# Constant setup on the Pool engine in the Mamba phase: completion waits between memsets, and the constant count

A Trainium2 kernel in raw Bass, reviewed for correctness before it was run.

## The reference

~~~python
import numpy as np
import jax
import jax.numpy as jnp
def _softmax(x, axis=-1):
    return jax.nn.softmax(x, axis=axis)
def _gelu(x):
    return jax.nn.gelu(x, approximate=True)
def _silu(x):
    return jax.nn.silu(x)
def _sigmoid(x):
    return jax.nn.sigmoid(x)
def _layernorm(x, axis=-1, eps=1e-05):
    m = jnp.mean(x, axis=axis, keepdims=True)
    v = jnp.var(x, axis=axis, keepdims=True)
    return (x - m) / jnp.sqrt(v + eps)
def _scatter_add(tgt, idx, src, axis=0):
    return tgt.at[idx].add(src)
def _segment_sum(src, seg, n):
    return jax.ops.segment_sum(src, seg, n)
kernel_name = 'mk_seq_postln_d1_jaxref_r4_8a79c0'
def setup_inputs(seed: int=0):
    np.random.seed(seed)
    _w = jnp.asarray
    def _L0_attn_setup():
        import jax, jax.numpy as jnp
        import numpy as np
        from functools import partial
        B_, L_, H_, DIN_, K_, N_, R_ = (2, 512, 256, 512, 4, 16, 64)
        def _selective_scan(x, delta, A, Bm, Cm, D):
            dA = jnp.exp(jnp.einsum('bld,dn->bldn', delta, A))
            dBx = jnp.einsum('bld,bln->bldn', delta * x, Bm)
            b, l, d, n = dA.shape
            def step(z, inp):
                dA_t, dBx_t, c_t = inp
                z = dA_t * z + dBx_t
                y = jnp.einsum('bdn,bn->bd', z, c_t)
                return (z, y)
            z0 = jnp.zeros((b, d, n), x.dtype)
            _, ys = jax.lax.scan(step, z0, (jnp.moveaxis(dA, 1, 0), jnp.moveaxis(dBx, 1, 0), jnp.moveaxis(Cm, 1, 0)))
            y = jnp.moveaxis(ys, 0, 1)
            return y + x * D
        key = jax.random.key(seed)
        ks = jax.random.split(key, 9)
        s = lambda f: 1.0 / f ** 0.5
        A = jnp.tile(jnp.arange(1, N_ + 1, dtype=jnp.float32)[None, :], (DIN_, 1))
        return {'hidden_states': jax.random.normal(ks[0], (B_, L_, H_), jnp.float32), 'w_in': jax.random.normal(ks[1], (2 * DIN_, H_), jnp.float32) * s(H_), 'w_conv': jax.random.normal(ks[2], (DIN_, 1, K_), jnp.float32) * s(DIN_), 'w_xproj': jax.random.normal(ks[3], (R_ + 2 * N_, DIN_), jnp.float32) * s(DIN_), 'w_dt': jax.random.normal(ks[4], (DIN_, R_), jnp.float32) * s(R_), 'b_dt': jnp.zeros((DIN_,), jnp.float32), 'A_log': jnp.log(A), 'D': jnp.ones((DIN_,), jnp.float32), 'w_out': jax.random.normal(ks[5], (H_, DIN_), jnp.float32) * s(DIN_)}
    _L0_attn_in = _L0_attn_setup()
    def _L0_ffn_setup():
        import jax, jax.numpy as jnp
        import numpy as np
        NUM_HEADS = 16
        TOP_K = 2
        key = jax.random.key(seed)
        ks = jax.random.split(key, 5)
        B, S, D, E = (4, 512, 256, 8)
        scale = 0.02
        return {'x': jax.random.normal(ks[0], (B, S, D), dtype=jnp.float32), 'W_qkv': jax.random.normal(ks[1], (D, 3 * D), dtype=jnp.float32) * scale, 'b_qkv': jnp.zeros((3 * D,), dtype=jnp.float32), 'W_gate': jax.random.normal(ks[2], (D, E), dtype=jnp.float32) * scale, 'b_gate': jnp.zeros((E,), dtype=jnp.float32), 'W_experts': jax.random.normal(ks[3], (E, D, D), dtype=jnp.float32) * scale, 'b_experts': jnp.zeros((E, D), dtype=jnp.float32)}
    _L0_ffn_in = _L0_ffn_setup()
    _d = {'L0_attn_hidden_states': _L0_attn_in['hidden_states'], 'L0_attn_w_in': _L0_attn_in['w_in'], 'L0_attn_w_conv': _L0_attn_in['w_conv'], 'L0_attn_w_xproj': _L0_attn_in['w_xproj'], 'L0_attn_w_dt': _L0_attn_in['w_dt'], 'L0_attn_b_dt': _L0_attn_in['b_dt'], 'L0_attn_A_log': _L0_attn_in['A_log'], 'L0_attn_D': _L0_attn_in['D'], 'L0_attn_w_out': _L0_attn_in['w_out'], 'L0_ffn_W_qkv': _L0_ffn_in['W_qkv'], 'L0_ffn_b_qkv': _L0_ffn_in['b_qkv'], 'L0_ffn_W_gate': _L0_ffn_in['W_gate'], 'L0_ffn_b_gate': _L0_ffn_in['b_gate'], 'L0_ffn_W_experts': _L0_ffn_in['W_experts'], 'L0_ffn_b_experts': _L0_ffn_in['b_experts']}
    _x0 = _d['L0_attn_hidden_states']
    _d['L0_attn_hidden_states'] = jax.random.normal(jax.random.fold_in(jax.random.key(seed), 1), (8, 1024, 256), dtype=_x0.dtype)
    del _x0
    return _d
def reference(L0_attn_hidden_states, L0_attn_w_in, L0_attn_w_conv, L0_attn_w_xproj, L0_attn_w_dt, L0_attn_b_dt, L0_attn_A_log, L0_attn_D, L0_attn_w_out, L0_ffn_W_qkv, L0_ffn_b_qkv, L0_ffn_W_gate, L0_ffn_b_gate, L0_ffn_W_experts, L0_ffn_b_experts):
    def _L0_attn_ref(hidden_states, w_in, w_conv, w_xproj, w_dt, b_dt, A_log, D, w_out):
        import jax, jax.numpy as jnp
        import numpy as np
        from functools import partial
        B_, L_, H_, DIN_, K_, N_, R_ = (2, 512, 256, 512, 4, 16, 64)
        def _selective_scan(x, delta, A, Bm, Cm, D):
            dA = jnp.exp(jnp.einsum('bld,dn->bldn', delta, A))
            dBx = jnp.einsum('bld,bln->bldn', delta * x, Bm)
            b, l, d, n = dA.shape
            def step(z, inp):
                dA_t, dBx_t, c_t = inp
                z = dA_t * z + dBx_t
                y = jnp.einsum('bdn,bn->bd', z, c_t)
                return (z, y)
            z0 = jnp.zeros((b, d, n), x.dtype)
            _, ys = jax.lax.scan(step, z0, (jnp.moveaxis(dA, 1, 0), jnp.moveaxis(dBx, 1, 0), jnp.moveaxis(Cm, 1, 0)))
            y = jnp.moveaxis(ys, 0, 1)
            return y + x * D
        b, l, h = hidden_states.shape
        d_in, n = A_log.shape
        hs_res = hidden_states @ w_in.T
        hs, res = (hs_res[..., :d_in], hs_res[..., d_in:])
        xc = jnp.moveaxis(hs, 1, 2)
        xc = jax.lax.conv_general_dilated(xc, w_conv, window_strides=(1,), padding=[(K_ - 1, 0)], dimension_numbers=('NCH', 'OIH', 'NCH'), feature_group_count=d_in)
        hs = jax.nn.silu(jnp.moveaxis(xc, 1, 2))
        A = -jnp.exp(A_log)
        x_dbl = hs @ w_xproj.T
        dt, Bm, Cm = (x_dbl[..., :R_], x_dbl[..., R_:R_ + n], x_dbl[..., R_ + n:])
        delta = jax.nn.softplus(dt @ w_dt.T + b_dt)
        y = _selective_scan(hs, delta, A, Bm, Cm, D)
        y = y * jax.nn.silu(res)
        return y @ w_out.T
    def _L0_ffn_ref(x, W_qkv, b_qkv, W_gate, b_gate, W_experts, b_experts):
        import jax, jax.numpy as jnp
        import numpy as np
        NUM_HEADS = 16
        TOP_K = 2
        B, S, D = x.shape
        H = NUM_HEADS
        hd = D // H
        E = W_gate.shape[-1]
        qkv = (x @ W_qkv + b_qkv).reshape(B, S, 3, H, hd)
        q, k, v = (qkv[:, :, 0], qkv[:, :, 1], qkv[:, :, 2])
        attn = jnp.einsum('bqhd,bkhd->bhqk', q, k) / jnp.sqrt(jnp.asarray(hd, x.dtype))
        attn = jax.nn.softmax(attn, axis=-1)
        attn_out = jnp.einsum('bhqk,bkhd->bqhd', attn, v).reshape(B, S, D)
        gate = jax.nn.softmax(x @ W_gate + b_gate, axis=-1)
        top_g, top_i = jax.lax.top_k(gate, TOP_K)
        combine = jnp.sum(jax.nn.one_hot(top_i, E, dtype=x.dtype) * top_g[..., None], axis=2)
        expert_out = jnp.einsum('bsd,edf->bsef', x, W_experts) + b_experts
        moe_out = jnp.einsum('bsef,bse->bsf', expert_out, combine)
        return attn_out + moe_out
    x = L0_attn_hidden_states
    x = _layernorm(x + _L0_attn_ref(x, L0_attn_w_in, L0_attn_w_conv, L0_attn_w_xproj, L0_attn_w_dt, L0_attn_b_dt, L0_attn_A_log, L0_attn_D, L0_attn_w_out), axis=-1)
    x = _layernorm(x + _L0_ffn_ref(x, L0_ffn_W_qkv, L0_ffn_b_qkv, L0_ffn_W_gate, L0_ffn_b_gate, L0_ffn_W_experts, L0_ffn_b_experts), axis=-1)
    return x
_drawn_inputs = setup_inputs
def setup_inputs(seed=0):
    import zlib
    import numpy as np
    out = dict(_drawn_inputs(seed))
    spreads = {'L0_attn_b_dt': (0.0, 2.0),
     'L0_attn_D': (1.0, 0.6),
     'L0_ffn_b_qkv': (0.0, 0.1),
     'L0_ffn_b_gate': (0.0, 0.1),
     'L0_ffn_b_experts': (0.0, 0.329)}
    factors = {'L0_attn_w_xproj': 8.0,
     'L0_attn_w_dt': 8.0,
     'L0_attn_A_log': 28.819,
     'L0_ffn_W_qkv': 5.679}
    for name, (base, spread) in spreads.items():
        noise = np.random.default_rng([zlib.crc32(name.encode()), seed]).standard_normal(out[name].shape)
        drawn = base * np.exp(spread * noise) if base else spread * noise
        out[name] = jnp.asarray(drawn.astype(out[name].dtype))
    for name, factor in factors.items():
        out[name] = (out[name] * factor).astype(out[name].dtype)
    return out
~~~

## The kernel before

This version failed with a data race:

~~~text
RaceCondition: Serialization hazard (Pool instruction with Q7 core 4 writing SBUF partitions 64-79 then Pool instruction with Q7 core 0 writing SBUF partitions 64-79): the earlier instruction is Pool instruction #6 and engine Pool is only synchronized with Pool instructions through #4 when the current instruction issues; two Q7 cores both reading, or both writing, the same 16 SBUF partitions at the same time can corrupt data and hang the Pool engine (seen on trn2 hardware). Make the Pool engine wait for the earlier instruction's completion before it issues the current one.
Earlier instruction:
I-462 :  PL Memset out=[dt.float32@eps_col1_set:[[1, 128], [1, 1]]] mode=Const constant=925353388  update:S[constants_ready1]++1
Current instruction:
I-463 :  PL Memset out=[dt.float32@w_dt_set+32768:[[512, 32], [1, 512]]] mode=Const constant=0 
~~~

Parts that the change does not touch are left out, as marked.

~~~python
from contextlib import ExitStack
import concourse.bass as bass
from concourse import mybir
F32 = mybir.dt.float32
BF16 = mybir.dt.bfloat16
F32R = mybir.dt.float32r
ALU = mybir.AluOpType
ACT = mybir.ActivationFunctionType
AX = mybir.AxisListType
P = 128
NB = 8
T = 1024
TT = T // P
H = 256
KH = H // P
DIN = 512
M = DIN // P
NS = 16
R = 64
KC = 4
PAD = KC - 1
HALF = 512
HEADS = 16
HD = H // HEADS
E = 8
QR = 6 * HD
QPART = (0, 0, 1, 1, 0, 2)
KPART = (0, 1, 0, 1, 2, 0)
QM = QR + 3
XD = R + 2 * NS
QD = 32
QN = 4
NG = 4
NI = 8
TB = 64
ZR = 8
AR = 4
SZ = 4
VC = 32
EPS = 1e-5
def ds(start, n):
    return bass.ds(start, n)
def layer_norm_stats(dve, stats, ln, chain, value):
    mean_e, mean_o, dev_e, dev_o = (stats[:, :, i] for i in (1, 4, 2, 5))
    dve.tensor_tensor(ln[:, 0, :], mean_e, mean_o, ALU.add).then_inc(chain, 1)
    dve.tensor_tensor(ln[:, 2, :], mean_e, mean_o, ALU.subtract).then_inc(chain, 1)
    dve.tensor_tensor(ln[:, 1, :], dev_e, dev_o, ALU.add).then_inc(chain, 1)
    dve.wait_ge(chain, value(3))
    dve.scalar_tensor_tensor(out=ln[:, 2, :], in0=ln[:, 2, :], scalar=0.25, in1=ln[:, 2, :],
                             op0=ALU.mult, op1=ALU.mult).then_inc(chain, 1)
    dve.tensor_scalar(ln[:, 0, :], ln[:, 0, :], -0.5, None, ALU.mult).then_inc(chain, 1)
    dve.wait_ge(chain, value(4))
    return dve.scalar_tensor_tensor(out=ln[:, 1, :], in0=ln[:, 1, :], scalar=1.0 / H, in1=ln[:, 2, :],
                                    op0=ALU.mult, op1=ALU.add)
def mamba_phase(nc, d):
    with ExitStack() as ctx:
        def sb(name, shape, dt=F32):
            return ctx.enter_context(nc.sbuf_tensor(name, shape, dt))
        def sem(name):
            return ctx.enter_context(nc.semaphore(name))
        ps = ctx.enter_context(nc.psum_tensor("ps1", [P, 8, HALF], F32))
        def pair(i):
            return ps[:, 2 * i:2 * i + 2, :].rearrange("p a b -> p (a b)")
        w_res = sb("w_res", [P, KH, DIN])
        w_io = sb("w_io", [P, KH * DIN])
        w_xp = sb("w_xp", [P, M, XD])
        w_dt = sb("w_dt", [XD + 1, DIN])
        w_conv = sb("w_conv", [P, M, KC])
        d_col = sb("d_col", [P, M])
        a_rep = sb("a_rep", [P, M, QN, NG])
        ident = sb("ident1", [P, P])
        eye = sb("eye", [P, TB])
        sum_q = sb("sum_q", [P, QD])
        d_diag = sb("d_diag", [P, M, P])
        one_col = sb("one_col1", [P, 1])
        eps_col = sb("eps_col1", [P, 1])
        xT = sb("xT", [P, KH, T])
        x_nat = sb("x_nat", [P, TT, H])
        hs = sb("hs", [P, M, T])
        s_res = sb("s_res", [P, M, T])
        x_dbl = sb("x_dbl", [XD + 1, T])
        b_t = sb("b_t", [P, NI, NS])
        sp_e = sb("sp_e", [P, T])
        sp_w = sb("sp_w", [P, T])
        a_raw = sp_e[:, 0:QN * M * NS].rearrange("p (j m n) -> p j m n", j=QN, m=M)
        delta = sb("delta", [P, T])
        u_t = sb("u_t", [P, NI, DIN])
        diag = sb("diag", [P, NI, NS, TB])
        c_rep = sb("c_rep", [P, NG, T])
        rep = sb("rep", [P, QN, T])
        dA = sb("dA", [P, AR, T])
        z = sb("z", [P, ZR, T])
        stats = sb("stats1", [P, TT, 6])
        ln = sb("ln1", [P, 3, TT])
        rstd = sb("rstd1", [P, TT])
        yg = s_res
        h_raw, tap_t = z[:, 0, :], z[:, 1, :]
        w_hs = w_io[:, :].rearrange("p (k n) -> p k n", k=KH)
        w_out = w_io[:, :].rearrange("p (m n) -> p m n", m=M)
        s_w = sem("weights_loaded1")
        s_const = sem("constants_ready1")
        s_a = sem("a_exp_done")
        s_wh = sem("w_hs_loaded")
        s_wo = sem("w_out_loaded")
        s_xt = sem("xT_loaded")
        s_xn = sem("x_loaded")
        s_ih = sem("hs_proj_done")
        s_ir = sem("res_proj_done")
        s_sr = sem("res_silu_done")
        s_he = sem("h_raw_taken")
        s_cv = sem("conv_step")
        s_cvd = sem("conv_done")
        s_cvp = sem("conv_step_pool")
        s_cvpd = sem("conv_done_pool")
        s_hs = sem("hs_done")
        s_xp = sem("x_proj_done")
        s_xd = sem("x_dbl_taken")
        s_bt = sem("b_turned")
        s_bte = sem("b_t_taken")
        s_dg = sem("diag_done")
        s_dt = sem("dt_proj_done")
        s_abs = sem("abs_done")
        s_exp = sem("exp_done")
        s_one = sem("one_plus_exp_done")
        s_ln = sem("log_done")
        s_spc = sem("softplus_step")
        s_dl = sem("delta_done")
        s_u = sem("u_done")
        s_tr = sem("u_turned")
        s_ut = sem("u_t_taken")
        s_cw = sem("c_written")
        s_cr = tuple(sem(f"c_rep_loaded{g}") for g in range(NG))
        s_rep = tuple(sem(f"delta_rep_loaded{j}") for j in range(QN))
        s_da = sem("dA_ready")
        s_dbx = sem("dBx_ready")
        s_free = sem("dBx_pair_free")
        s_dls = sem("delta_seen")
        s_z = sem("z_ready")
        s_zc = sem("zC_ready")
        s_y = sem("zC_added")
        s_yg = sem("y_gated")
        s_o = sem("out_proj_done")
        s_r = sem("residual_added")
        s_lns = sem("ln1_step")
        s_ve = sem("mean_var_done")
        s_lv = sem("log_var_done")
        s_rs = sem("rstd_done")
        s_xc = sem("x1_centred")
        s_x1 = sem("x1_done")
        s_st = sem("x1_stored")
        block = ctx.enter_context(nc.Block())
        U = M * NG * QN
        CONSTS = 3 + M
        WEIGHTS = 16 * (4 + 4 + 2 + 4 + 1 + 16)
        X_ORDER = (0, 2, 3, 1)
        Y, IN, XP = 0, 1, 3
        POOL_M = 1
        @block.sync
        def _(sp):
            def load_xT(b):
                sp.dma_start(xT[:, :, :], d["xT"][ds(b, 1)].rearrange("o (k p) t -> p (o k) t", p=P)).then_inc(s_xt, 16)
            def load_x(b):
                sp.dma_start(x_nat[:, :, :], d["x"][ds(b, 1)].rearrange("o (t p) h -> p (o t) h", p=P)).then_inc(s_xn, 16)
            def store_x1(b):
                sp.wait_ge(s_x1, (b + 1) * TT)
                sp.dma_start(d["x1"][ds(b, 1)].rearrange("o (t p) h -> p (o t) h", p=P), x_nat[:, :, :]).then_inc(s_st, 16)
            def load_rep(b, m):
                sp.wait_ge(s_dl, b * M + (m + 1))
                sp.sem_inc(s_dls, 1)
                for j in range(QN):
                    sp.wait_ge(s_da, b * U + (m * 16 + j - 4 + 1 + AR))
                    for q in range(4):
                        sp.dma_start(rep[q * QD:(q + 1) * QD, j, :], delta[j * QD:(j + 1) * QD, :]).then_inc(s_rep[j], 16)
            def load_w_hs():
                sp.dma_start(w_hs, d["w_in"][:, 0:DIN].rearrange("(k p) n -> p k n", p=P)).then_inc(s_wh, 16)
            def prologue(c):
                sp.wait_ge(s_xd, c + 1)
                sp.dma_start(d["c"][ds(c, 1)].rearrange("o n t -> (o n) t"), x_dbl[R + NS:R + 2 * NS, :]).then_inc(s_cw, 16)
                sp.wait_ge(s_cw, (c + 1) * 16)
                sp.wait_ge(s_zc, c * U + 1)
                for g in range(NG):
                    for q in range(4):
                        n = g * 4 + q
                        sp.dma_start(c_rep[q * QD:(q + 1) * QD, g, :],
                                     d["c"][ds(c, 1), n, :].broadcast_to([QD, T])).then_inc(s_cr[g], 16)
                load_rep(c, 0)
                sp.dma_start(w_out, d["w_out"].rearrange("(k p) n -> p k n", p=P)).then_inc(s_wo, 16)
            def units(b, more):
                load_rep(b, 1)
                if more:
                    sp.wait_ge(s_o, (b + 1) * 4)
                    load_w_hs()
                store_x1(b)
                sp.wait_ge(s_st, (b + 1) * 16)
                load_x(b)
                load_rep(b, 2)
                load_rep(b, 3)
                if more:
                    sp.wait_ge(s_ir, (b + 1) * M)
                    load_xT(b + 1)
            load_xT(0)
            load_w_hs()
            sp.dma_start(w_res[:, :, :], d["w_in"][:, DIN:2 * DIN].rearrange("(k p) n -> p k n", p=P)).then_inc(s_w, 16)
            sp.dma_start(w_xp[:, :, :], d["w_xp"].rearrange("(k p) n -> p k n", p=P)).then_inc(s_w, 16)
            sp.dma_start(w_conv[:, :, :], d["w_conv"]).then_inc(s_w, 16)
            sp.dma_start(d_col[:, :], d["d"]).then_inc(s_w, 16)
            for q in range(4):
                sp.dma_start(sum_q[q * QD:(q + 1) * QD, :], d["ident"][0:QD, 0:QD]).then_inc(s_w, 16)
            for r in range(2):
                sp.dma_start(eye[r * TB:(r + 1) * TB, :], d["ident"][0:TB, 0:TB]).then_inc(s_w, 16)
            sp.dma_start(ident[:, :], d["ident"]).then_inc(s_w, 16)
            for q in range(4):
                for j in range(QN):
                    sp.dma_start(a_raw[q * QD:(q + 1) * QD, j, :, :], d["a_log"][j * QD:(j + 1) * QD, :, :]).then_inc(s_w, 16)
            sp.wait_ge(s_const, 3)
            sp.dma_start(w_dt[0:R, :], d["w_dt"]).then_inc(s_w, 16)
            for m in range(M):
                sp.dma_start(w_dt[XD:XD + 1, m * P:(m + 1) * P], d["b_dt"][:, m:m + 1].rearrange("p o -> o p"),
                             allow_slow_non_contiguous=True).then_inc(s_w, 16)
            load_x(0)
            prologue(0)
            with sp.Fori(0, NB - 1) as b:
                units(b, True)
                prologue(b + 1)
            units(NB - 1, False)
            store_x1(NB)
            sp.wait_ge(s_st, (NB + 1) * 16)
        @block.gpsimd
        def _(pool):
            pool.sem_inc(s_zc, 1)
            pool.memset(one_col[:, :], 1.0).then_inc(s_const, 1)
            pool.memset(eps_col[:, :], EPS).then_inc(s_const, 1)
            pool.memset(w_dt[R:XD, :], 0.0)
            pool.memset(x_dbl[XD:XD + 1, :], 1.0)
            pool.memset(s_res[:, :, :], 0.0).then_inc(s_const, 1)
            pool.wait_ge(s_w, WEIGHTS)
            for m in range(M):
                pool.tensor_scalar(d_diag[:, m, :], ident[:, :], d_col[:, m:m + 1], None, ALU.mult).then_inc(s_const, 1)
            def conv(c):
                m = POOL_M
                at = c * (2 * KC - 3)
                pool.wait_ge(s_he, c + 1)
                pool.wait_ge(s_z, c * U + SZ)
                for j in range(KC):
                    tap = tap_t if j else hs[:, m, :]
                    weight = w_conv[:, m, PAD - j:PAD - j + 1].broadcast_to([P, T - j])
                    mult = pool.tensor_tensor(tap[:, 0:T - j], h_raw[:, 0:T - j], weight, ALU.mult)
                    if j:
                        mult.then_inc(s_cvp, 1)
                        pool.wait_ge(s_cvp, at + (2 * j - 1))
                        pool.tensor_tensor(hs[:, m, j:T], hs[:, m, j:T], tap[:, 0:T - j], ALU.add).then_inc(s_cvp if j < KC - 1 else s_cvpd, 1)
                        if j < KC - 1:
                            pool.wait_ge(s_cvp, at + 2 * j)
            def prologue(c):
                conv(c)
                pool.wait_ge(s_bte, c + 1)
                pool.wait_ge(s_dbx, c * U + 1)
                for g in range(NG):
                    first, last = g * 4, (g + 1) * 4
                    pool.tensor_tensor(diag[:, :, first:last, :],
                                       eye[:, :].unsqueeze(1).unsqueeze(1).broadcast_to([P, NI, 4, TB]),
                                       b_t[:, :, first:last].unsqueeze(3).broadcast_to([P, NI, 4, TB]), ALU.mult).then_inc(s_dg, 1)
            def units(b):
                for k in range(U):
                    i = b * U + k
                    pool.wait_ge(s_z, i + (SZ + 1))
                    if k < 16 and k % QN == 0:
                        pool.wait_ge(s_cr[k // QN], (b + 1) * 64)
                    pool.tensor_tensor(z[:, k % ZR, :], z[:, k % ZR, :], c_rep[:, k // QN % NG, :], ALU.mult).then_inc(s_zc, 1)
            prologue(0)
            with pool.Fori(0, NB - 1) as b:
                units(b)
                prologue(b + 1)
            units(NB - 1)
        @block.tensor
        def _(pe):
            pe.sem_inc(s_y, ZR // QN)
            pe.sem_inc(s_dbx, 1)
            def in_proj(col, bank, half, then):
                w, col = (w_hs, col) if col < M else (w_res, col - M)
                for k in range(KH):
                    mm = pe.matmul(ps[:, bank + half, :], w[:, k, col * P:(col + 1) * P],
                                   xT[:, k, half * HALF:(half + 1) * HALF], start=(k == 0), stop=(k == KH - 1))
                if half == 1:
                    mm.then_inc(then, 1)
            def dt_proj(m, to):
                for half in range(2):
                    mm = pe.matmul(ps[:, 2 * to + half, :], w_dt[:, m * P:(m + 1) * P],
                                   x_dbl[:, half * HALF:(half + 1) * HALF], start=True, stop=True)
                mm.then_inc(s_dt, 1)
            def turn_u(b, m, to):
                pe.wait_ge(s_u, b * M + (m + 1))
                for i in range(NI):
                    for r in range(2):
                        t = r * HALF + i * TB
                        mm = pe.matmul(ps[r * TB:(r + 1) * TB, 2 * to + i // 4, (i % 4) * P:(i % 4 + 1) * P], sp_w[:, t:t + TB],
                                       ident[:, :], start=True, stop=True)
                mm.then_inc(s_tr, 1)
            def dbx(b, k):
                m, g, j = k // 16, k // QN % NG, k % QN
                if k % 16 == 0:
                    pe.wait_ge(s_ut, b * M + (m + 1))
                if k < 16 and k % QN == 0:
                    pe.wait_ge(s_dg, b * NG + (g + 1))
                pe.wait_ge(s_z, b * U + (k + SZ - 1))
                pe.sem_inc(s_free, 1)
                for i in range(NI):
                    for r in range(2):
                        rows = slice(r * TB, (r + 1) * TB)
                        for q in range(4):
                            mm = pe.matmul(ps[q * QD:(q + 1) * QD, 2 + 2 * (k % 2) + r, i * TB:(i + 1) * TB],
                                           u_t[rows, i, m * P + j * QD:m * P + (j + 1) * QD],
                                           diag[rows, i, g * 4 + q, :], start=True, stop=True)
                mm.then_inc(s_dbx, 1)
            def d_times_hs(m):
                for half in range(2):
                    pe.matmul(ps[:, half, :], d_diag[:, m, :], hs[:, m, half * HALF:(half + 1) * HALF],
                              start=True, stop=False, skip_group_check=True)
            def add(b, grp):
                m, g = grp // NG, grp % NG
                if g == 0:
                    pe.wait_ge(s_yg, b * M + (m + 1))
                    d_times_hs(m)
                pe.wait_ge(s_zc, b * U + (grp * QN + QN + 1))
                for half in range(2):
                    for j in range(QN):
                        mm = pe.matmul(ps[j * QD:(j + 1) * QD, half, :], sum_q[:, :],
                                       z[:, (grp * QN + j) % ZR, half * HALF:(half + 1) * HALF],
                                       start=False, stop=(g == NG - 1), skip_group_check=True)
                mm.then_inc(s_y, 1)
            def out_proj(b, t):
                a = t // 2
                if t % 2 == 0:
                    if a >= 2:
                        pe.wait_ge(s_r, b * 4 + (a - 1))
                for m in range(M):
                    mm = pe.matmul(ps[:, 6 + a % 2, (t % 2) * H:(t % 2 + 1) * H],
                                   yg[:, m, t * P:(t + 1) * P], w_out[:, m, :], start=(m == 0), stop=(m == M - 1))
                if t % 2:
                    mm.then_inc(s_o, 1)
            def first_in_proj(c):
                pe.wait_ge(s_xt, (c + 1) * 16)
                pe.wait_ge(s_wh, (c + 1) * 16)
                for half in range(2):
                    in_proj(0, 6, half, s_ih)
            def prologue(c):
                pe.wait_ge(s_z, c * U + (SZ - 1))
                for half in range(2):
                    in_proj(1, 2, half, s_ih)
                if not isinstance(c, int):
                    add(c - 1, NG * M - 1)
                pe.wait_ge(s_z, c * U + SZ)
                for half in range(2):
                    in_proj(2, 4, half, s_ih)
                pe.wait_ge(s_yg, c * M + 1)
                for half in range(2):
                    in_proj(3, 0, half, s_ih)
                for n, m in enumerate(X_ORDER):
                    pe.wait_ge(s_hs, c * M + (n + 1))
                    for half in range(2):
                        mm = pe.matmul(ps[0:XD, 6 + half, :], w_xp[:, m, :], hs[:, m, half * HALF:(half + 1) * HALF],
                                       start=(n == 0), stop=(n == M - 1))
                mm.then_inc(s_xp, 1)
                pe.wait_ge(s_xd, c + 1)
                dt_proj(0, IN)
                rows = slice(R, R + NS)
                for i in range(NI):
                    for r in range(2):
                        t = r * HALF + i * TB
                        mm = pe.matmul(ps[r * TB:(r + 1) * TB, 4, i * NS:(i + 1) * NS], x_dbl[rows, t:t + TB],
                                       ident[rows, rows], start=True, stop=True)
                mm.then_inc(s_bt, 1)
                dt_proj(1, XP)
                turn_u(c, 0, Y)
            def units(b, more):
                for k in range(U):
                    dbx(b, k)
                    if k == 6:
                        turn_u(b, 1, XP)
                    if k >= 6 and k % QN == 2:
                        add(b, (k - 6) // QN)
                    if k == 7:
                        pe.wait_ge(s_ut, b * M + 2)
                        pe.wait_ge(s_wo, (b + 1) * 16)
                    if 7 <= k < 15:
                        out_proj(b, k - 7)
                    if k in (15, 16):
                        pe.wait_ge(s_r, b * 4 + (3 + k - 15))
                        in_proj(M, 6, k - 15, s_ir)
                    if k == 20:
                        pe.wait_ge(s_sr, b * M + 1)
                        dt_proj(2, XP)
                    if k == 25:
                        turn_u(b, 2, XP)
                    if k == 28:
                        pe.wait_ge(s_ut, b * M + 3)
                    if k in (28, 29):
                        in_proj(M + 1, 6, k - 28, s_ir)
                    if k == 36:
                        pe.wait_ge(s_sr, b * M + 2)
                        dt_proj(3, XP)
                    if k == 41:
                        turn_u(b, 3, XP)
                    if k == 44:
                        pe.wait_ge(s_ut, b * M + 4)
                    if k in (44, 45):
                        in_proj(M + 2, 6, k - 44, s_ir)
                    if k == 54:
                        pe.wait_ge(s_sr, b * M + 3)
                    if k in (54, 55):
                        in_proj(M + 3, 6, k - 54, s_ir)
                    if k == 60 and more:
                        pe.wait_ge(s_sr, b * M + 4)
                        pe.wait_ge(s_xt, (b + 2) * 16)
                        pe.wait_ge(s_wh, (b + 2) * 16)
                    if k in (60, 61) and more:
                        in_proj(0, 6, k - 60, s_ih)
            pe.wait_ge(s_w, WEIGHTS)
            first_in_proj(0)
            prologue(0)
            with pe.Fori(0, NB - 1) as b:
                units(b, True)
                prologue(b + 1)
            units(NB - 1, False)
            add(NB - 1, NG * M - 1)
            pe.wait_ge(s_yg, NB * M + 1)
            pe.wait_ge(s_sr, NB * M)
            for t in range(TT):
                out_proj(NB, t)
        @block.scalar
        def _(act):
            act.wait_ge(s_w, WEIGHTS)
            for q in range(4):
                rows = slice(q * QD, (q + 1) * QD)
# ... lines 435 to 437 left out
            act.sem_inc(s_da, AR)
            act.wait_ge(s_const, CONSTS)
            act.wait_ge(s_a, 4 * M)
            act.activation(a_rep[:, :, :, :], a_rep[:, :, :, :], ACT.Copy, scale=-1.0).then_inc(s_a, 1)
# ... lines 442 to 484 left out
            def prologue(c):
# ... lines 486 to 490 left out
                act.wait_ge(s_xp, c + 1)
                act.activation(x_dbl[0:XD, :], pair(XP)[0:XD, :], ACT.Copy).then_inc(s_xd, 1)
                softplus(c, 0)
                act.wait_ge(s_bt, c + 1)
# ... lines 495 to 537 left out
        def _(dve):
            dve.sem_inc(s_z, SZ)
            dve.sem_inc(s_yg, 1)
            dve.wait_ge(s_w, WEIGHTS)
            dve.wait_ge(s_const, CONSTS)
            def conv(c, n):
                m = (0, 2, 3)[n]
# ... lines 545 to 618 left out
def attention_phase(nc, d):
    with ExitStack() as ctx:
        def sb(name, shape, dt=F32):
            return ctx.enter_context(nc.sbuf_tensor(name, shape, dt))
        def sem(name):
            return ctx.enter_context(nc.semaphore(name))
        ps = ctx.enter_context(nc.psum_tensor("ps2", [P, 8, HALF], F32))
        def pair(i):
            return ps[:, 2 * i:2 * i + 2, :].rearrange("p a b -> p (a b)")
        GV = H + E
        QUARTERS = P // VC
# ... lines 630 to 668 left out
        s_w = sem("weights_loaded2")
        s_const = sem("constants_ready2")
        s_wh = sem("weights_high_part")
        s_wa = sem("weights_high_part_scalar")
# ... lines 673 to 723 left out
        WEIGHTS = 16 * 5
        CONSTS = 4
        PRE = 2
        EU = TT * E // 2
        EARLY = tuple(u for u in range(13, EU) if u % 2 or u in (16, 20, 22, 24, 26, 28))
        EBANK = tuple((u + 4) % 8 if u < 8 else 4 + u % 3 for u in range(EU))
        EPREV = tuple(max((v for v in range(u) if EBANK[v] == EBANK[u]), default=None) for u in range(EU))
        TERMS = tuple((k, w, x) for k in range(KH) for w, x in ((0, 0), (0, 1), (1, 0)))
# ... lines 732 to 786 left out
        def _(pool):
            pool.sem_inc(s_pv, TT)
            pool.sem_inc(s_pa, 4)
            pool.memset(k_st[QR:QM, :, :], 1.0).then_inc(s_const, 1)
            pool.wait_ge(s_const, 1)
            pool.memset(v_h[:, :, HD:VC], 0.0).then_inc(s_const, 1)
            pool.wait_ge(s_const, 2)
            pool.memset(v_h[:, :, HD:HD + 1], 1.0).then_inc(s_const, 1)
            pool.memset(eps_col[:, :], EPS).then_inc(s_const, 1)
            pool.wait_ge(s_const, CONSTS)
            pool.wait_ge(s_wa, 2)
            pool.tensor_tensor(w_e[:, 1, :, :], raw_e, w_e[:, 0, :, :], ALU.subtract).then_inc(s_we, 1)
# ... lines 799 to 814 left out
        def _(pe):
# ... lines 816 to 970 left out
            for t in range(4):
                v_proj(0, t)
            pe.wait_ge(s_const, CONSTS)
            pe.wait_ge(s_we, 1)
            experts(0)
# ... lines 976 to 980 left out
        def _(act):
# ... lines 982 to 986 left out
            act.activation(w_e[:, 0, :, :], raw_e, ACT.Copy).then_inc(s_wa, 1)
            act.wait_ge(s_const, CONSTS)
            def exp_unit(b, h, kt, half):
                g = b * HEADS + h
# ... lines 991 to 1060 left out
        def _(dve):
# ... lines 1062 to 1247 left out
            for mt in range(2 * KH):
                split_qk(0, mt)
            dve.wait_ge(s_const, CONSTS)
            dve.wait_ge(s_we, 1)
            for t in range(4):
# ... lines 1253 to 1262 left out
def build(nc, d):
    d["c"] = nc.dram_tensor("c_scratch", (NB, NS, T), F32, kind="Internal").ap()
    d["x1"] = nc.dram_tensor("x1_rows", (NB + 1, T, H), F32, kind="Internal").ap()
    mamba_phase(nc, d)
    attention_phase(nc, d)
def kernel(**inputs):
# ... lines 1269 to 1282 left out
    arrays = {
        "x": x, "xT": x.transpose(0, 2, 1),
        "w_in": a["L0_attn_w_in"].T, "w_xp": a["L0_attn_w_xproj"].T, "w_dt": a["L0_attn_w_dt"].T,
        "w_out": a["L0_attn_w_out"].T, "w_conv": per_channel(a["L0_attn_w_conv"][:, 0, :]),
        "b_dt": per_channel(a["L0_attn_b_dt"]), "d": per_channel(a["L0_attn_D"]),
# ... lines 1288 to 1296 left out
    for name, v in arrays.items():
        v = np.ascontiguousarray(v)
        maps["in_" + name] = v
        d[name] = nc.dram_tensor("in_" + name, v.shape, mybir.dt.from_np(v.dtype), kind="ExternalInput").ap()
    d["out"] = nc.dram_tensor("out", (NB, T, H), F32, kind="ExternalOutput").ap()
    d["x1"] = nc.dram_tensor("x1_scratch", (NB, T, H), F32, kind="Internal").ap()
    d["qk"] = nc.dram_tensor("qk_scratch", (3, 2 * KH * P, T), BF16, kind="Internal").ap()
# ... lines 1304 to 1307 left out
~~~

## The change

The change orders the Pool memsets that prepare constants for the first phase. `w_dt[R:XD, :]` and `x_dbl[XD:XD + 1, :]` start at partitions 64 and 96, so other Q7 cores serve those partitions than in the full-width memsets around them. Each of these memsets now increments `s_const`, and Pool waits for that count before issuing the next one whose core mapping differs. `CONSTS` grows from `3 + M` to `5 + M` to cover the two new increments.

~~~diff
--- before.py
+++ after.py
@@ -149,9 +149,9 @@
         s_x1 = sem("x1_done")
         s_st = sem("x1_stored")
         block = ctx.enter_context(nc.Block())
         U = M * NG * QN
-        CONSTS = 3 + M
+        CONSTS = 5 + M
         WEIGHTS = 16 * (4 + 4 + 2 + 4 + 1 + 16)
         X_ORDER = (0, 2, 3, 1)
         Y, IN, XP = 0, 1, 3
         POOL_M = 1
@@ -229,10 +229,13 @@
         def _(pool):
             pool.sem_inc(s_zc, 1)
             pool.memset(one_col[:, :], 1.0).then_inc(s_const, 1)
             pool.memset(eps_col[:, :], EPS).then_inc(s_const, 1)
-            pool.memset(w_dt[R:XD, :], 0.0)
-            pool.memset(x_dbl[XD:XD + 1, :], 1.0)
+            pool.wait_ge(s_const, 2)
+            pool.memset(w_dt[R:XD, :], 0.0).then_inc(s_const, 1)
+            pool.wait_ge(s_const, 3)
+            pool.memset(x_dbl[XD:XD + 1, :], 1.0).then_inc(s_const, 1)
+            pool.wait_ge(s_const, 4)
             pool.memset(s_res[:, :, :], 0.0).then_inc(s_const, 1)
             pool.wait_ge(s_w, WEIGHTS)
             for m in range(M):
                 pool.tensor_scalar(d_diag[:, m, :], ident[:, :], d_col[:, m:m + 1], None, ALU.mult).then_inc(s_const, 1)
~~~

## The check

The check is the build for the chip, then a run in the instruction-level simulator with its race detector on. The run must end, and the outputs must be finite and agree with the reference within bounds. The ways it can end:

A. it passes
B. a data race: two accesses to the same memory (SBUF, PSUM or DRAM) that nothing orders, a PSUM bank conflict among them
C. a semaphore race: a wait that different increments can meet, or an increment or clear that is not ordered with a wait and can change what the wait sees
D. deadlock or hang: instructions wait on each other for ever, whether the build finds the cycle, the simulator stops, or the run times out
E. NaN or inf turns up in an output or on the way
F. wrong values: finite, but they differ from the reference by more than the check allows
G. a read of memory that was never written or still holds another tile's data, or an access out of bounds
H. the build refuses the kernel: no space, an operand or instruction that the hardware rules do not allow, or a check of the builder such as low-precision accumulation
I. the chip stops the program with an error

## The review, before the run

**Pool ordering (the reported hazard).** The GPSIMD reference says consecutive Pool instructions do not hold the Q7 cores against each other, so a semaphore wait is needed.
- `one_col` and `eps_col` cover 128 partitions with the same core mapping, so they need no wait between them.
- `wait_ge(s_const, 2)` precedes the `w_dt` memset on partitions 64–95.
- `wait_ge(s_const, 3)` precedes the `x_dbl` memset on partition 96.
- `wait_ge(s_const, 4)` precedes the full-width `s_res` memset.
- Every later Pool instruction in this phase (`d_diag`, conv, `diag`, `z`) starts at partition 0 with 128 partitions. The reported hazard is closed.

In the attention phase, `k_st[QR:QM]` at partition 96 is followed by `pool.wait_ge(s_const, 1)`. What precedes it is the block boundary, presumed to synchronise Pool.

**Count of `s_const`.** Five memsets plus M = 4 `tensor_scalar` instructions give 9, and `CONSTS = 5 + M` = 9. Pool is the only incrementer, and the intermediate values 2, 3 and 4 are each reached in one way only. No deadlock: Pool reaches 3 without needing SP.

**`sp.wait_ge(s_const, 3)`.** It used to mean all memsets; it now means `w_dt` is done.
- The DMAs behind it write `w_dt` rows 0–63 and row 96, disjoint from rows 64–95.
- PE no longer inherits the `x_dbl` and `s_res` memsets through SP.
- `dt_proj` waits on `s_xd`, which ACT raises after `act.wait_ge(s_const, CONSTS)`, so row 96 of `x_dbl` is ordered.
- `s_res` is first read by `out_proj`, behind waits on DVE and ACT work that follows their own `CONSTS` waits. Safe.

**Count of `s_w`: the place that deserves the least trust.** The DMAs that increment it in the sync block are:
- `w_res`, `w_xp`, `w_conv`, `d_col`: 4
- `sum_q`: 4
- `eye`: 2
- `ident`: 1
- `a_raw`: 16
- `w_dt[0:R, :]`: 1
- `w_dt[XD:XD + 1, ...]` for m in range(M): 4

That is 32 DMAs, or 512. The constant is `WEIGHTS = 16 * (4 + 4 + 2 + 4 + 1 + 16)` = 16 × 31 = 496. The single loads `ident` and `w_dt` need a 1 each, and only one is counted.

PE, ACT, DVE and Pool all use `wait_ge(s_w, WEIGHTS)`, and SP issues all 32 DMAs without waiting for any of them. The DMA page says completions are not FIFO per issuing engine, and that two DMAs in flight on one semaphore can fill each other's count. Any 31 completions, or a mixture of partial ones, satisfy 496. The wait therefore proves no particular load complete: `ident` and `d_col` for Pool's `d_diag`, `a_raw` for ACT's exponentials, `w_xp` and `w_dt` for PE.

Elsewhere the code avoids partial waits, with one semaphore per group in `s_cr` and `s_rep` and full multiples of 64. This wait is the exception. The earlier run stopped at Pool's third memset of the phase, before any `s_w` wait could be met, so it says nothing about this count.

In simulated time the missing load probably lands well before use, so wrong numbers or NaN are unlikely. A race detector should object when an `s_w` wait is met while another increment is still outstanding. If it reports the consumer instead, it would be a data race on one of the loaded tensors. If it takes the queue as in order, later DMA waits could hide the fault.

**Other checks.** Shapes, dtypes and addresses are unchanged, and the memset starts at 64 and 96 were already accepted by the build. The initial credits (`s_zc`, `s_z`, `s_yg`, `s_da`) are untouched. Numerics are unchanged. The main loops have not been shown to run clean, so some risk remains there.

Chances: A 0.11, B 0.19, C 0.60, D 0.02, E 0.01, F 0.03, G 0.02, H 0.01, I 0.01.

Forecast: C.

## The result

The version failed with a semaphore race.

~~~text
SemaphoreRace: Activation (I-10299) waits for semaphore $100 weights_loaded1 >= 496, which can be met by SP (I-54) (incremented it to 16), SP (I-55) (incremented it to 32), SP (I-56) (incremented it to 48), SP (I-57) (incremented it to 64), SP (I-58) (incremented it to 80), SP (I-59) (incremented it to 96), SP (I-60) (incremented it to 112), SP (I-61) (incremented it to 128), SP (I-62) (incremented it to 144), SP (I-63) (incremented it to 160), SP (I-64) (incremented it to 176), SP (I-65) (incremented it to 192), SP (I-66) (incremented it to 208), SP (I-67) (incremented it to 224), SP (I-68) (incremented it to 240), SP (I-69) (incremented it to 256), SP (I-70) (incremented it to 272), SP (I-71) (incremented it to 288), SP (I-72) (incremented it to 304), SP (I-73) (incremented it to 320), SP (I-74) (incremented it to 336), SP (I-75) (incremented it to 352), SP (I-76) (incremented it to 368), SP (I-77) (incremented it to 384), SP (I-78) (incremented it to 400), SP (I-79) (incremented it to 416), SP (I-80) (incremented it to 432), SP (I-82) (incremented it to 448), SP (I-83) (incremented it to 464), SP (I-84) (incremented it to 480), SP (I-85) (incremented it to 496) and also by SP (I-55) (incremented it to 32), SP (I-56) (incremented it to 48), SP (I-57) (incremented it to 64), SP  [cut]
~~~

## The repair

A later version passed the same check. Against the failing version:

~~~diff
--- before.py
+++ after.py
@@ -145,19 +145,19 @@
         s_ve = sem("mean_var_done")
         s_lv = sem("log_var_done")
         s_rs = sem("rstd_done")
         s_xc = sem("x1_centred")
         s_x1 = sem("x1_done")
         s_st = sem("x1_stored")
         block = ctx.enter_context(nc.Block())
         U = M * NG * QN
         CONSTS = 5 + M
-        WEIGHTS = 16 * (4 + 4 + 2 + 4 + 1 + 16)
+        WEIGHTS = 16 * (4 + 4 + 2 + 1 + 16 + 1 + M)
         X_ORDER = (0, 2, 3, 1)
         Y, IN, XP = 0, 1, 3
         POOL_M = 1
         @block.sync
         def _(sp):
             def load_xT(b):
                 sp.dma_start(xT[:, :, :], d["xT"][ds(b, 1)].rearrange("o (k p) t -> p (o k) t", p=P)).then_inc(s_xt, 16)
             def load_x(b):
                 sp.dma_start(x_nat[:, :, :], d["x"][ds(b, 1)].rearrange("o (t p) h -> p (o t) h", p=P)).then_inc(s_xn, 16)
~~~

## Why

**The fault.** `WEIGHTS` is one DMA short. The constant reads `WEIGHTS = 16 * (4 + 4 + 2 + 4 + 1 + 16)`, which is 16 × 31 = 496. The sync block issues 32 DMAs that increment `s_w` by 16, for a final value of 512:

| Loads | DMAs | Running value |
|---|---|---|
| `w_res`, `w_xp`, `w_conv`, `d_col` | 4 | 64 |
| `sum_q` | 4 | 128 |
| `eye` | 2 | 160 |
| `ident` | 1 | 176 |
| `a_raw` | 16 | 432 |
| `w_dt[0:R, :]` | 1 | 448 |
| `w_dt[XD:XD + 1, ...]`, one per m | 4 | 512 |

Beside the four in the first row, two single loads exist, `ident` and `w_dt[0:R, :]`, but the sum holds only one term of 1.

**How the message arises.** The tool lists I-54 to I-80, which is 27 DMAs reaching 432, and then I-82 to I-85, which reach 448 to 496. That fits the table: 27 loads come before `sp.wait_ge(s_const, 3)`. The gap at I-81 fits that wait, although the message does not name it. I-85 is then the third of the four `b_dt` loads, and the fourth is the 32nd increment.

SP waits for none of the 32 completions before the next issue, so they are unordered. The wait for 496 is met by the first 31, or equally by a set that leaves out I-54 and takes the uncounted load instead. The second list in the message begins at I-55, as this predicts, before the text is cut.

The wait is on Activation, and `act.wait_ge(s_w, WEIGHTS)` is the one printed there. Pool, PE and DVE wait for the same value.

**Why it shows only now.** The `WEIGHTS` line stands unchanged in the version before. There, the third increment of `s_const` came from the `s_res` memset. The race stopped the run at the `w_dt` memset, so SP was still held at `sp.wait_ge(s_const, 3)` and `s_w` could reach at most 432. The memset waits removed that earlier stop, and the older miscount was met next.

**The repair.** The single changed line is `WEIGHTS = 16 * (4 + 4 + 2 + 1 + 16 + 1 + M)`. With M = 4 it is 16 × 32 = 512, and its terms follow the issue order of the loads. No proper subset of the 32 increments reaches 512, so the wait is met only when every load has completed. This is a cure: every consumer is now ordered behind every load, with no check bypassed. The line serves all four engines, since each waits on the same name. The attention phase has its own `WEIGHTS = 16 * 5`, which is not concerned.

The later version passed with `CONSTS = 5 + M` in place, so the Pool memset order and the constant count are sound under this check.

**What the evidence does not settle.** Whether the failing version would have computed wrong values is not run. The cut message does not show whether Pool, PE or DVE would have been reported too, nor why Activation came first.

## On a chip

Yes, it could do harm: the Trainium skill's page "DMA: Bandwidth & Descriptors" states that completion is not FIFO per issuing engine and that DMAs in flight on one semaphore can fill each other's count, with stale data seen on trn2. A wait for 496 of 512 can pass with up to 16 of the increments missing, from one load or spread over several, so an engine could read a stale weight or constant. How often this would strike in this kernel is not run.

## The review in hindsight

The review was right in cause and letter. The deciding step was to list every `s_w` DMA in the sync block and set the total of 32 against the factors in `WEIGHTS`, a line that the change did not touch. It then asked what the shortfall means: "Any 31 completions, or a mixture of partial ones, satisfy 496", which is the substance of the tool's message.

It also explained why the earlier failure was no evidence for the count: that run stopped "before any `s_w` wait could be met". The instruction numbers agree with this, since only 27 loads precede SP's wait on `s_const`.

The 0.19 for a data race left room for the checker to name the consumer first; it named the wait. The later pass with the memset lines unchanged bears out the findings on the Pool order and on `CONSTS`.

## What to carry to other kernels

When a wait covers many DMAs on one semaphore, list every `then_inc` on it, multiply by its loop trips, and compare the sum with the constant. Where the loads are in flight together, a value below the total does not mean that all but the last load have landed, because any of them, or parts of several, may be the missing one. When a change clears a failure that came early in a run, recheck the counts that the run had not yet reached. Building the constant from terms in the order of the loads, with loop bounds such as `M` by name, makes the comparison easy.
